# A change to a kernel

A Trainium2 kernel in Tile for eight cores. Each change is traced through the code before it is run; then its result is given, and at the end why.

## The inputs

From the reference program:

~~~python
kernel_name = 'mk_adaln_d1_jaxref_r8_e93e4c'
_drawn_inputs = setup_float32
def setup_float32(seed: int=0):
    np.random.seed(seed)
    _w = jnp.asarray
    def _L0_attn_setup():
        import jax, jax.numpy as jnp
        import numpy as np
        B, T, D = (4, 512, 128)
        EPS = 1e-06
        key = jax.random.key(0)
        ks = jax.random.split(key, 9)
        s = 0.02
        f32 = jnp.float32
        return {'x_seq': jax.random.normal(ks[0], (B, T, D), f32), 'W_q': jax.random.normal(ks[1], (D, D), f32) * s, 'b_q': jax.random.normal(ks[2], (D,), f32) * s, 'W_k': jax.random.normal(ks[3], (D, D), f32) * s, 'b_k': jax.random.normal(ks[4], (D,), f32) * s, 'W_v': jax.random.normal(ks[5], (D, D), f32) * s, 'b_v': jax.random.normal(ks[6], (D,), f32) * s, 'W_a': jax.random.normal(ks[7], (D, D), f32) * s, 'b_a': jax.random.normal(ks[8], (D,), f32) * s}
    _L0_attn_in = _L0_attn_setup()
    def _L0_ffn_setup():
        import jax, jax.numpy as jnp
        import numpy as np
        B, S, D, H, E, K = (4, 128, 128, 256, 8, 2)
        key = jax.random.key(0)
        ks = jax.random.split(key, 5)
        s = 0.02
        return {'x': jax.random.normal(ks[0], (B, S, D), jnp.float32), 'W1': jax.random.normal(ks[1], (E, H, D), jnp.float32) * s, 'b1': jnp.zeros((E, H), jnp.float32), 'W2': jax.random.normal(ks[2], (E, D, H), jnp.float32) * s, 'b2': jnp.zeros((E, D), jnp.float32), 'Wg': jax.random.normal(ks[3], (E, D), jnp.float32) * s, 'bg': jnp.zeros((E,), jnp.float32)}
    _L0_ffn_in = _L0_ffn_setup()
    _L0_c = _w((lambda *s: np.random.randn(*s).astype(np.float32) * 0.05)(16, 128))
    _L0_wmod = _w((lambda *s: np.random.randn(*s).astype(np.float32) * 0.05)(128, 6 * 128) * 128 ** (-0.5))
    _d = {'L0_attn_x_seq': _L0_attn_in['x_seq'], 'L0_attn_W_q': _L0_attn_in['W_q'], 'L0_attn_b_q': _L0_attn_in['b_q'], 'L0_attn_W_k': _L0_attn_in['W_k'], 'L0_attn_b_k': _L0_attn_in['b_k'], 'L0_attn_W_v': _L0_attn_in['W_v'], 'L0_attn_b_v': _L0_attn_in['b_v'], 'L0_attn_W_a': _L0_attn_in['W_a'], 'L0_attn_b_a': _L0_attn_in['b_a'], 'L0_ffn_W1': _L0_ffn_in['W1'], 'L0_ffn_b1': _L0_ffn_in['b1'], 'L0_ffn_W2': _L0_ffn_in['W2'], 'L0_ffn_b2': _L0_ffn_in['b2'], 'L0_ffn_Wg': _L0_ffn_in['Wg'], 'L0_ffn_bg': _L0_ffn_in['bg'], 'L0_c': _L0_c, 'L0_wmod': _L0_wmod}
    _x0 = _d['L0_attn_x_seq']
    _d['L0_attn_x_seq'] = jax.random.normal(jax.random.fold_in(jax.random.key(0), 1), (16, 256, 128), dtype=_x0.dtype)
    del _x0
    return _d
def setup_float32(seed=0):
    import zlib
    import numpy as np
    out = dict(_drawn_inputs(seed))
    spreads = {'L0_ffn_b1': (0.0, 0.8), 'L0_ffn_b2': (0.0, 0.456), 'L0_ffn_bg': (0.0, 0.717)}
    factors = {'L0_attn_W_q': 8.0,
     'L0_attn_b_q': 48.165,
     'L0_attn_W_k': 8.0,
     'L0_attn_b_k': 60.669,
     'L0_attn_W_v': 6.253,
     'L0_attn_b_v': 8.0,
     'L0_attn_W_a': 8.0,
     'L0_attn_b_a': 8.0,
     'L0_ffn_W1': 7.168,
     'L0_ffn_W2': 5.469,
     'L0_ffn_Wg': 3.318}
    for name, (base, spread) in spreads.items():
        noise = np.random.default_rng([zlib.crc32(name.encode()), seed]).standard_normal(out[name].shape)
        drawn = base * np.exp(spread * noise) if base else spread * noise
        out[name] = jnp.asarray(drawn.astype(out[name].dtype))
    for name, factor in factors.items():
        out[name] = (out[name] * factor).astype(out[name].dtype)
    return out
def setup_inputs():
    return {k: jnp.asarray(v).astype(jnp.bfloat16) for k, v in setup_float32(0).items()}
~~~

## The kernel

This version passes the check below.

~~~python
import concourse.bass as bass
import concourse.tile as tile
from concourse import mybir
from concourse.libnrt import ArmIdentity, get_dma_mask_from_physical
F32 = mybir.dt.float32
BF16 = mybir.dt.bfloat16
U32 = mybir.dt.uint32
ALU = mybir.AluOpType
ACT = mybir.ActivationFunctionType
CORES = ("core_a", "core_b", "hbm")
NARMS = 128
def input_shard_spec():
    return {
        "L0_attn_x_seq": (CORES, None, None),
        "L0_c": (CORES, None),
        "L0_ffn_W1": (CORES, None, None),
        "L0_ffn_W2": (CORES, None, None),
    }
def chip_ranks(arm):
    base = arm.logical - arm.logical % 8
    got = {}
    for k in range(NARMS):
        a = ArmIdentity(k, n=NARMS)
        if base <= a.logical < base + 8:
            got[a.logical - base] = a
    return got
def kernel(tc, ins, outs):
    nc = tc.nc
    E = mybir.EngineType
    with (
        tc.tile_pool(name="sb", bufs=1) as sb,
        tc.tile_pool(name="hp", bufs=4) as hp,
        tc.tile_pool(name="psm", bufs=4, space=bass.MemoryType.PSUM) as psm,
        tc.tile_pool(name="psw", bufs=2, space=bass.MemoryType.PSUM) as psw,
        tc.tile_pool(name="psa", bufs=1, space=bass.MemoryType.PSUM) as psa,
    ):
        with tc.manual_schedule(engines={E.PE, E.Activation, E.DVE, E.Pool}):
            emit(tc, nc, ins, outs[0], sb, hp, psm, psw, psa)
def emit(tc, nc, ins, out_d, sb, hp, psm, psw, psa):
    v, s, g, pe, sy = nc.vector, nc.scalar, nc.gpsimd, nc.tensor, nc.sync
    B = range(2)
    def pair(shape, dt, nm):
        return [sb.tile(shape, dt, name=f"{nm}{b}") for b in B]
    x = sb.tile([128, 2, 2, 128], BF16, name="x")
    cT = sb.tile([128, 2], BF16, name="cT")
    wmod = sb.tile([128, 768], BF16, name="wmod")
    wat = {n: sb.tile([128, 128], BF16, name="w" + n) for n in "akqv"}
    bat = {n: sb.tile([128, 1], BF16, name="b" + n) for n in "akqv"}
    w1 = sb.tile([128, 2, 128], BF16, name="w1")
    w2 = sb.tile([128, 256], BF16, name="w2")
    wg = sb.tile([128, 8], BF16, name="wg")
    b1 = sb.tile([128, 8, 2], BF16, name="b1")
    b2 = sb.tile([8, 128], BF16, name="b2")
    bgb = sb.tile([128, 8], BF16, name="bgb")
    sy.dma_start(out=x[:], in_=ins["L0_attn_x_seq"][:, :, :].rearrange("b (p j) d -> p b j d", j=2))
    sy.dma_start(out=cT[:], in_=ins["L0_c"][:, :].rearrange("b d -> d b"))
    sy.dma_start(out=wmod[:], in_=ins["L0_wmod"][:, :])
    for n in "akq":
        sy.dma_start(out=wat[n][:], in_=ins[f"L0_attn_W_{n}"][:, :])
    def bias(n):
        sy.dma_start(out=bat[n][:], in_=ins[f"L0_attn_b_{n}"][:].unsqueeze(1))
    bias("a")
    sy.dma_start(out=w1[:], in_=ins["L0_ffn_W1"][:, :, :].rearrange("e (p c) d -> p (e c) d", c=2))
    sy.dma_start(out=w2[:], in_=ins["L0_ffn_W2"][:, :, :].rearrange("e o h -> o (e h)"))
    bias("k")
    bias("q")
    sy.dma_start(out=wat["v"][:], in_=ins["L0_attn_W_v"][:, :])
    bias("v")
    sy.dma_start(out=wg[:], in_=ins["L0_ffn_Wg"][:, :].rearrange("e d -> d e"))
    sy.dma_start(out=bgb[:], in_=ins["L0_ffn_bg"][:].unsqueeze(0).to_broadcast([128, 8]))
    sy.dma_start(out=b1[:], in_=ins["L0_ffn_b1"][:, :].rearrange("e (p c) -> p e c", c=2))
    sy.dma_start(out=b2[:], in_=ins["L0_ffn_b2"][:, :])
    dz = sb.tile([128, 128], BF16, name="dz")
    v.memset(dz[:], 0.0)
    warm = sb.tile([1, 1], F32, name="warm")
    v.memset(warm[:], 1.0)
    s.activation(warm[:], warm[:], ACT.Sqrt)
    epst = sb.tile([128, 1], F32, name="epst")
    v.memset(epst[:], 1e-5)
    idb = sb.tile([128, 128], BF16, name="idb")
    g.memset(idb[:], 0.0)
    g.affine_select(out=idb[:], in_=idb[:], compare_op=ALU.not_equal, fill=1.0, base=0,
                    pattern=[[-1, 128]], channel_multiplier=1)
    einv = sb.tile([128, 2], F32, name="einv")
    v.memset(einv[:], 0.36787944117144233)
    mhalf = sb.tile([128, 2], F32, name="mhalf")
    v.memset(mhalf[:], -0.5)
    moda = sb.tile([128, 6, 2], F32, name="moda")
    v.memset(moda[:], 0.0)
    v.memset(moda[:, 1:5:3, :], 1.0)
    mask = sb.tile([128, 384], BF16, name="mask")
    v.memset(mask[:], 1.0)
    onesb = sb.tile([1, 128], BF16, name="onesb")
    v.memset(onesb[:], 1.0)
    ones128 = sb.tile([128, 128], F32, name="ones128")
    v.memset(ones128[:], 1.0)
    va = pair([128, 2, 129], BF16, "va")
    sc = pair([128, 512], BF16, "sc")
    every = pair([128, 8, 256], BF16, "every")
    wall = sb.tile([128, 8, 4, 128], BF16, name="wall")
    for b in B:
        v.memset(va[b][:, :, 128:129], 1.0)
        v.memset(sc[b][:, 0:128], 0.0)
    v.memset(every[0][:], 0.0)
    idf = sb.tile([128, 128], F32, name="idf")
    g.memset(idf[:], 0.0)
    g.affine_select(out=idf[:], in_=idf[:], compare_op=ALU.not_equal, fill=1.0, base=0,
                    pattern=[[-1, 128]], channel_multiplier=1)
    for o in (0, 128):
        g.affine_select(out=mask[:, o:o + 128], in_=mask[:, o:o + 128], compare_op=ALU.is_ge, fill=0.0,
                        base=0, pattern=[[1, 128]], channel_multiplier=-1)
    iot = sb.tile([128, 8], U32, name="iot")
    g.iota(iot[:], pattern=[[1, 8]], base=0, channel_multiplier=0)
    bank = psa.tile([128, 512], F32, name="bank", tag="a")
    def warm_pe(n):
        for _ in range(n):
            pe.matmul(bank[:, 256:384], lhsT=dz[:], rhs=dz[:], start=True, stop=True)
    def ln_tiles(nm):
        return (sb.tile([128, 2, 6], F32, name="st" + nm), sb.tile([128, 2, 2], F32, name="mv" + nm),
                sb.tile([128, 2], F32, name="rs" + nm))
    def bn(ln, src, j):
        v.bn_stats(ln[0][:, j, :], src[:, j, :])
    def aggr(ln):
        for j in B:
            v.bn_aggr(ln[1][:, j, :], ln[0][:, j, :])
    def rstd_pool(ln):
        v.tensor_scalar(ln[2][:], ln[1][:, :, 1], 1e-5, None, ALU.add)
        g.tensor_tensor(ln[2][:], ln[2][:], mhalf[:], ALU.pow)
    def ln_apply(dst, src, ln):
        for j in B:
            v.tensor_scalar(dst[:, j, :], src[:, j, :], ln[1][:, j, 0:1], ln[2][:, j:j + 1], ALU.subtract, ALU.mult)
    lnA = [ln_tiles(f"a{b}") for b in B]
    lnB = [ln_tiles(f"b{b}") for b in B]
    xn = pair([128, 2, 128], BF16, "xn")
    hT = pair([128, 256], BF16, "hT")
    A = pair([128, 256], F32, "A")
    kT = pair([128, 256], BF16, "kT")
    qT = pair([128, 256], BF16, "qT")
    G = pair([128, 256], F32, "G")
    wk = pair([128, 256], BF16, "wk")
    x2 = pair([128, 2, 128], F32, "x2")
    rd = pair([128, 2], F32, "rd")
    xm = pair([128, 2, 128], F32, "xm")
    h2b = pair([128, 256], BF16, "h2b")
    h2f = pair([128, 256], F32, "h2f")
    comb = pair([128, 2, 8], F32, "comb")
    combT = pair([8, 256], BF16, "combT")
    gbb = sb.tile([128, 2, 2, 128], F32, name="gbb")
    mod = sb.tile([128, 6, 2], F32, name="mod")
    wT = sb.tile([128, 3, 128], BF16, name="wT")
    wmine = sb.tile([128, 4, 128], BF16, name="wmine")
    wv = sb.tile([128, 256], BF16, name="wv")
    sg = sb.tile([128, 2], F32, name="sg")
    silu = sb.tile([128, 2], BF16, name="silu")
    ph, pa, pkq, psc, pn, ph2, pl = ([None, None] for _ in range(7))
    warm_pe(30)
    g.tensor_tensor(sg[:], einv[:], cT[:], ALU.pow)
    for j in B:
        bn(lnA[0], x[:, 0], j)
    aggr(lnA[0])
    s.activation(lnA[0][2][:], lnA[0][1][:, :, 1], ACT.Sqrt, bias=epst[:])
    s.activation(warm[:], warm[:], ACT.Sigmoid)
    v.tensor_scalar(sg[:], sg[:], 1.0, None, ALU.add)
    bn(lnA[1], x[:, 1], 0)
    v.reciprocal(sg[:], sg[:])
    v.reciprocal(lnA[0][2][:], lnA[0][2][:])
    v.tensor_tensor(silu[:], sg[:], cT[:], ALU.mult)
    pm = psa.tile([128, 6, 2], F32, name="pm", tag="s")
    for j in range(6):
        pe.matmul(pm[:, j, :], lhsT=wmod[:, j * 128:(j + 1) * 128], rhs=silu[:], start=True, stop=True)
    pw = psw.tile([128, 3, 128], BF16, name="pw", tag="w")
    for i, n in enumerate("akq"):
        pe.transpose(pw[:, i, :], wat[n][:], idb[:])
    s.activation(wT[:], pw[:], ACT.Copy)
    def lnT(b):
        ph[b] = psm.tile([128, 2, 128], BF16, name="ph", tag="m")
        for j in B:
            pe.transpose(ph[b][:, j, :], xn[b][:, j, :], idb[:])
    def hview(b):
        return hT[b][:].rearrange("d (p j) -> d j p", j=2)
    ln_apply(xn[0], x[:, 0], lnA[0])
    lnT(0)
    bn(lnA[1], x[:, 1], 1)
    v.tensor_tensor(mod[:], pm[:], moda[:], ALU.add)
    aggr(lnA[1])
    rstd_pool(lnA[1])
    v.tensor_scalar(hview(0), ph[0][:], mod[:, 1, 0:1], mod[:, 0, 0:1], ALU.mult, ALU.add)
    gate = sb.tile([128, 4, 2], F32, name="gate")
    sgn = sb.tile([128, 2, 2], F32, name="sgn")
    gm = sb.tile([128, 2, 2], F32, name="gm")
    dga = sb.tile([128, 2, 128], BF16, name="dga")
    dgb = sb.tile([128, 2, 2, 128], F32, name="dgb")
    gv = mod[:, 2::3, :]
    v.tensor_scalar(sgn[:], gv, 0.0, 2.0, ALU.is_ge, ALU.mult)
    v.scalar_tensor_tensor(gm[:], gv, -1.0, gv, ALU.mult, ALU.max)
    v.tensor_scalar(gm[:], gm[:], 0.25, None, ALU.max)
    v.scalar_tensor_tensor(gate[:, 0:2, :], sgn[:], -1.0, gm[:], ALU.add, ALU.mult)
    for b in B:
        v.tensor_scalar(dga[:, b, :], idb[:], gate[:, 0, b:b + 1], None, ALU.mult)
    bvb = sb.tile([128, 128], BF16, name="bvb")
    g.tensor_copy(bvb[:], bat["v"][:].to_broadcast([128, 128]))
    g.memset(every[1][:], 0.0)
    def proj_a(b):
        pa[b] = psm.tile([128, 256], F32, name="pa", tag="m")
        pe.matmul(pa[b][:], lhsT=wT[:, 0, :], rhs=hT[b][:], start=True, stop=True)
        s.activation(A[b][:], pa[b][:], ACT.Sigmoid, bias=bat["a"][:])
    def proj_kq(b):
        pkq[b] = psm.tile([128, 2, 256], F32, name="pkq", tag="m")
        for i in B:
            pe.matmul(pkq[b][:, i, :], lhsT=wT[:, 1 + i, :], rhs=hT[b][:], start=True, stop=True)
    def evac_k(b):
        s.activation(kT[b][:], pkq[b][:, 0, :], ACT.Relu, bias=bat["k"][:])
    def evac_q(b):
        s.activation(qT[b][:], pkq[b][:, 1, :], ACT.Relu, bias=bat["q"][:])
    def eps(b):
        v.tensor_scalar(A[b][:], A[b][:], 1e-6, None, ALU.add)
    def scan(b):
        rv = A[b][:, ::-1]
        v.tensor_tensor_scan(G[b][:, ::-1], rv, rv, 1.0, ALU.mult, ALU.bypass)
    def wkmul(b):
        v.tensor_tensor(wk[b][:], kT[b][:], G[b][:], ALU.mult)
    def scores(b):
        psc[b] = psm.tile([128, 384], F32, name="psc", tag="m")
        pe.matmul(psc[b][:, 0:128], lhsT=wk[b][:, 128:256], rhs=qT[b][:, 128:256], start=True, stop=True)
        pe.matmul(psc[b][:, 128:384], lhsT=wk[b][:, 0:128], rhs=qT[b][:], start=True, stop=True)
    def values(b):
        pv = psw.tile([128, 2, 128], F32, name="pv", tag="w")
        bs = slice(b * 128, (b + 1) * 128)
        for k in B:
            pe.matmul(pv[:, k, :], lhsT=hT[b][:, k * 128:(k + 1) * 128], rhs=wv[:, bs], start=True, stop=False)
            pe.matmul(pv[:, k, :], lhsT=bvb[:], rhs=dga[:, b, :], start=False, stop=True)
        s.activation(va[b][:, :, 0:128], pv[:], ACT.Copy)
    def masked(b):
        v.tensor_tensor(sc[b][:, 128:512], psc[b][:], mask[:], ALU.mult)
    def numer(b):
        pn[b] = psm.tile([128, 2, 129], F32, name="pn", tag="m")
        for j in B:
            pe.matmul(pn[b][:, j, :], lhsT=sc[b][:, 256 + j:512:2], rhs=va[b][:, 0, :], start=True, stop=False)
            pe.matmul(pn[b][:, j, :], lhsT=sc[b][:, j:256:2], rhs=va[b][:, 1, :], start=False, stop=True)
    def denom(b):
        v.tensor_scalar(rd[b][:], pn[b][:, :, 128], 1e-6, None, ALU.add)
        v.reciprocal(rd[b][:], rd[b][:])
    def resid(b, j):
        v.scalar_tensor_tensor(x2[b][:, j, :], pn[b][:, j, 0:128], rd[b][:, j:j + 1], x[:, b, j, :],
                               ALU.mult, ALU.add)
    def gate_rows():
        pgb = psa.tile([128, 4, 128], F32, name="pgb", tag="s")
        pe.matmul(pgb[:].rearrange("p i d -> p (i d)"), lhsT=ones128[:],
                  rhs=dgb[:].rearrange("p i b d -> p (i b d)"), start=True, stop=True)
        s.activation(gbb[:], pgb[:].rearrange("p (i b) d -> p i b d", i=2), ACT.Copy)
    def own_expert():
        pT = psw.tile([128, 4, 128], BF16, name="pT", tag="w")
        w2v = w2[:].rearrange("o (p c) -> o c p", c=2)
        for c in B:
            pe.transpose(pT[:, c, :], w1[:, c, :], idb[:])
            pe.transpose(pT[:, 2 + c, :], w2v[:, c, :], idb[:])
        v.tensor_copy(wmine[:], pT[:])
    def wv_fold():
        pwv = psw.tile([128, 256], F32, name="pwv", tag="w")
        pe.matmul(pwv[:], lhsT=wat["v"][:], rhs=dga[:].rearrange("p b d -> p (b d)"), start=True, stop=True)
        s.activation(wv[:], pwv[:], ACT.Copy)
    warm_pe(6)
    proj_a(0)
    proj_kq(0)
    evac_k(0)
    evac_q(0)
    wv_fold()
    ln_apply(xn[1], x[:, 1], lnA[1])
    warm_pe(6)
    lnT(1)
    s.activation(hview(1), ph[1][:], ACT.Identity, scale=mod[:, 1, 1:2], bias=mod[:, 0, 1:2])
    eps(0)
    scan(0)
    values(0)
    wkmul(0)
    own_expert()
    proj_a(1)
    proj_kq(1)
    scores(0)
    masked(0)
    warm_pe(6)
    v.reciprocal(gate[:, 2:4, :], gate[:, 0:2, :])
    with tc.collective(replica_groups=[list(range(8))], shared_outs=[wall[:]], sems=1) as cc:
        inc = cc.remote_dma_broadcast_einops(wall[:].rearrange("p e k d -> p e (k d)"),
                                             wmine[:].rearrange("p k d -> p (k d)"), remote_sem=cc.sems[0],
                                             repeat="R p f -> S p R f")
        g.tensor_scalar(A[1][:], A[1][:], 1e-6, None, ALU.add)
        for i in B:
            g.tensor_scalar(dgb[:, 1 - i, 0, :], idf[:], gate[:, 3 - 2 * i, 0:1], None, ALU.mult)
        numer(0)
        denom(0)
        evac_k(1)
        evac_q(1)
        resid(0, 0)
        resid(0, 1)
        bn(lnB[0], x2[0], 0)
        bn(lnB[0], x2[0], 1)
        aggr(lnB[0])
        rstd_pool(lnB[0])
        scan(1)
        wkmul(1)
        warm_pe(16)
        values(1)
        scores(1)
        warm_pe(8)
        for i in B:
            g.tensor_scalar(dgb[:, 1 - i, 1, :], idf[:], gate[:, 3 - 2 * i, 1:2], None, ALU.mult)
        cc.wait_inc(cc.sems[0], inc, acquire=[wall[:]])
    def ln2_tr(b):
        ph2[b] = psm.tile([128, 2, 128], F32, name="ph2", tag="m")
        for j in B:
            pe.transpose(ph2[b][:, j, :], xm[b][:, j, :], idf[:])
        h2v = ph2[b][:].rearrange("d j p -> d (j p)")
        if b == 0:
            s.activation(h2b[b][:], h2v, ACT.Identity, scale=mod[:, 4, b:b + 1], bias=mod[:, 3, b:b + 1])
            v.tensor_scalar(h2f[b][:], h2v, mod[:, 4, b:b + 1], mod[:, 3, b:b + 1], ALU.mult, ALU.add)
        else:
            s.activation(h2f[b][:], h2v, ACT.Identity, scale=mod[:, 4, b:b + 1], bias=mod[:, 3, b:b + 1])
            g.tensor_copy(h2b[b][:], h2f[b][:])
    wgT = sb.tile([128, 8], F32, name="wgT")
    b1f = sb.tile([128, 8, 2], F32, name="b1f")
    lg = pair([128, 2, 8], F32, "lg")
    mx = pair([128, 2, 8], F32, "mx")
    ix = pair([128, 2, 8], U32, "ix")
    dl = pair([128, 2, 2], F32, "dl")
    tw = pair([128, 2, 2], F32, "tw")
    eq = pair([128, 2, 2, 8], F32, "eq")
    def logits(b):
        pl[b] = psa.tile([128, 2, 8], F32, name="pl", tag="s")
        for j in (1, 0):
            pe.matmul(pl[b][:, j, :], lhsT=h2f[b][:, j * 128:(j + 1) * 128], rhs=wgT[:], start=True, stop=True)
    def top2(b):
        v.tensor_tensor(lg[b][:], pl[b][:], bgb[:].unsqueeze(1).to_broadcast([128, 2, 8]), ALU.add)
        for j in B:
            v.max(mx[b][:, j, :], lg[b][:, j, :])
        v.tensor_tensor(dl[b][:], mx[b][:, :, 0:2], mx[b][:, :, 0:2][:, :, ::-1], ALU.subtract)
        s.activation(tw[b][:], dl[b][:], ACT.Sigmoid)
        for j in B:
            v.max_index(ix[b][:, j, :], mx[b][:, j, :], lg[b][:, j, :])
        v.tensor_tensor(eq[b][:], iot[:].unsqueeze(1).unsqueeze(1).to_broadcast([128, 2, 2, 8]),
                        ix[b][:, :, 0:2].unsqueeze(3).to_broadcast([128, 2, 2, 8]), ALU.is_equal)
    def combine(b):
        v.tensor_tensor(eq[b][:], eq[b][:], tw[b][:].unsqueeze(3).to_broadcast([128, 2, 2, 8]), ALU.mult)
        v.tensor_tensor(comb[b][:], eq[b][:, :, 0, :], eq[b][:, :, 1, :], ALU.add)
    def combine_tr(b):
        pct = psa.tile([8, 256], F32, name="pct", tag="s")
        for j in B:
            pe.transpose(pct[:, j * 128:(j + 1) * 128], comb[b][:, j, :], idf[:])
        s.activation(combT[b][:], pct[:], ACT.Copy)
    mine = pair([128, 2, 128], BF16, "mine")
    x2g = pair([128, 2, 128], F32, "x2g")
    acc = [None, None]
    pz, he, py, pd = {}, {}, {}, {}
    ON_DVE = ((0, 1), (1, 1), (1, 3), (1, 5))
    def z(b, e):
        pz[b, e] = psm.tile([128, 2, 256], F32, name="pz", tag="m")
        for c in B:
            pe.matmul(pz[b, e][:, c, :], lhsT=wall[:, e, c, :], rhs=h2b[b][:], start=True, stop=True)
    def act(b, e):
        he[b, e] = hp.tile([128, 2, 256], BF16, name="he")
        for c in B:
            if (b, e) in ON_DVE:
                v.tensor_scalar(he[b, e][:, c, :], pz[b, e][:, c, :], b1f[:, e, c:c + 1], 0.0, ALU.add, ALU.max)
            else:
                s.activation(he[b, e][:, c, :], pz[b, e][:, c, :], ACT.Relu, bias=b1f[:, e, c:c + 1])
    def y(b, e):
        i = e % 2
        if i == 0:
            py[b, e // 2] = psw.tile([128, 2, 2, 128], F32, name="py", tag="w")
        for j in B:
            for c in B:
                pe.matmul(py[b, e // 2][:, i, j, :], lhsT=he[b, e][:, c, j * 128:(j + 1) * 128],
                          rhs=wall[:, e, 2 + c, :], start=(c == 0), stop=(c == 1))
    def scale(b, q):
        pd[b, q] = hp.tile([128, 2, 2, 128], BF16, name="pd")
        cv = comb[b][:, :, 2 * q:2 * q + 2].rearrange("p j e -> p e j")
        v.tensor_tensor(pd[b, q][:], py[b, q][:], cv.unsqueeze(3).to_broadcast([128, 2, 2, 128]), ALU.mult)
    def fold_x2(b):
        g.tensor_tensor(x2g[b][:], x2[b][:], gbb[:, 1, b:b + 1, :].to_broadcast([128, 2, 128]), ALU.mult)
    def acc_first(b):
        acc[b] = bank[:, 0:256].rearrange("p (j d) -> p j d", j=2)
        pe.matmul(acc[b].rearrange("p j d -> p (j d)"), lhsT=idf[:], rhs=x2g[b][:].rearrange("p j d -> p (j d)"),
                  start=True, stop=False)
        for j in B:
            pe.matmul(acc[b][:, j, :], lhsT=combT[b][:, j * 128:(j + 1) * 128], rhs=b2[:], start=False, stop=False)
    def acc_pd(b, q):
        for i in B:
            pe.matmul(acc[b].rearrange("p j d -> p (j d)"), lhsT=idb[:],
                      rhs=pd[b, q][:, i].rearrange("p j d -> p (j d)"), start=False, stop=(q == 3 and i == 1))
    def send(b):
        v.tensor_tensor(mine[b][:], acc[b], gbb[:, 0, b:b + 1, :].to_broadcast([128, 2, 128]), ALU.mult)
        with tc.collective(replica_groups=[list(range(8))], shared_outs=[every[b][:]], sems=1,
                           alternate_barrier_sems=True) as cc:
            recv = cc.sems[0]
            for arm in tc.SwitchCoreId([mybir.EngineType.Pool], n=NARMS):
                ranks = chip_ranks(arm)
                me = arm.logical % 8
                dst = ranks[0]
                if me == 0:
                    total = sum(bin(get_dma_mask_from_physical(ranks[r].pa.phys, dst.pa.phys)).count("1")
                                for r in range(1, 8))
                    cc.wait_entry_barrier(synchronizes=[every[b][:]])
                    cc.wait_inc(recv, total, acquire=[every[b][:]])
                else:
                    cc.remote_dma(every[b][:, me, :], mine[b][:].rearrange("p j d -> p (j d)"),
                                  remote_sem=recv, pid=dst.pa.pnc, routing_id=dst.pa.rid,
                                  dma_engine_mask=get_dma_mask_from_physical(arm.pa.phys, dst.pa.phys))
        ov = out_d[:, :, :].rearrange("(r b) (p j) d -> b p r (j d)", b=2, j=2)[b]
        sy.dma_start(out=ov[:, 1:8, :], in_=every[b][:, 1:8, :])
        sy.dma_start(out=ov[:, 0, :], in_=mine[b][:].rearrange("p j d -> p (j d)"))
    def ln_apply_pool(dst, src, ln):
        for j in B:
            g.tensor_scalar(dst[:, j, :], src[:, j, :], ln[1][:, j, 0:1], ln[2][:, j:j + 1], ALU.subtract, ALU.mult)
    ln_apply(xm[0], x2[0], lnB[0])
    ln2_tr(0)
    masked(1)
    for n in range(3):
        z(0, n)
    v.tensor_copy(b1f[:], b1[:])
    v.tensor_copy(wgT[:], wg[:])
    logits(0)
    act(0, 0)
    act(0, 1)
    numer(1)
    denom(1)
    top2(0)
    resid(1, 0)
    resid(1, 1)
    bn(lnB[1], x2[1], 0)
    combine(0)
    bn(lnB[1], x2[1], 1)
    aggr(lnB[1])
    rstd_pool(lnB[1])
    ln_apply_pool(xm[1], x2[1], lnB[1])
    act(0, 2)
    seq = [(b, e) for b in B for e in range(8)]
    for n, (b, e) in enumerate(seq):
        if n + 3 < 16:
            z(*seq[n + 3])
        y(b, e)
        if e % 2 == 1:
            scale(b, e // 2)
        if b == 0:
            if e == 0:
                gate_rows()
                combine_tr(0)
            if e == 2:
                fold_x2(0)
                ln2_tr(1)
                fold_x2(1)
            if e == 4:
                logits(1)
                top2(1)
                acc_first(0)
            if e == 5:
                combine(1)
                acc_pd(0, 0)
            if e == 6:
                combine_tr(1)
            if e == 7:
                acc_pd(0, 1)
        if n + 3 < 16:
            act(*seq[n + 3])
        if b == 1:
            if e == 0:
                acc_pd(0, 2)
            if e == 1:
                acc_pd(0, 3)
                send(0)
            if e == 3:
                acc_first(1)
                acc_pd(1, 0)
            if e == 5:
                acc_pd(1, 1)
    acc_pd(1, 2)
    acc_pd(1, 3)
    send(1)
~~~

## The check

Each version is built for the chip and then run in the instruction-level simulator with its race detector on. The run must end, and the outputs must be finite and agree with the reference within bounds. A version can fail by a data race, a semaphore race, a deadlock, NaN or inf, wrong values, a read of memory that it has not written, or a refusal by the build. The simulator fills memory that was never written with NaN and refuses most reads of bytes that still belong to an earlier tile. Tile gives a tile its slot at its first write; tiles of one tag take their slots in the order in which the code first writes them, while other ready work may be reordered; a deadlock over slots is found when the kernel is built.

## Change 1, to the kernel above

~~~diff
--- before.py
+++ after.py
@@ -103,14 +103,23 @@
         v.memset(sc[b][:, 0:128], 0.0)
     v.memset(every[0][:], 0.0)
     idf = sb.tile([128, 128], F32, name="idf")
-    g.memset(idf[:], 0.0)
-    g.affine_select(out=idf[:], in_=idf[:], compare_op=ALU.not_equal, fill=1.0, base=0,
-                    pattern=[[-1, 128]], channel_multiplier=1)
-    for o in (0, 128):
-        g.affine_select(out=mask[:, o:o + 128], in_=mask[:, o:o + 128], compare_op=ALU.is_ge, fill=0.0,
-                        base=0, pattern=[[1, 128]], channel_multiplier=-1)
     iot = sb.tile([128, 8], U32, name="iot")
-    g.iota(iot[:], pattern=[[1, 8]], base=0, channel_multiplier=0)
+    epsr = sb.tile([1, 2, 129], F32, name="epsr")
+    v.memset(epsr[:], 0.0)
+    v.memset(epsr[:, :, 128:129], 1e-6)
+    onesf = sb.tile([1, 128], F32, name="onesf")
+    v.memset(onesf[:], 1.0)
+    ebase = sb.tile([128, 2], F32, name="ebase")
+    v.memset(ebase[:], 2.718281828459045)
+    g.memset(every[1][:], 0.0)
+    def late_constants():
+        g.memset(idf[:], 0.0)
+        g.affine_select(out=idf[:], in_=idf[:], compare_op=ALU.not_equal, fill=1.0, base=0,
+                        pattern=[[-1, 128]], channel_multiplier=1)
+        for o in (0, 128):
+            g.affine_select(out=mask[:, o:o + 128], in_=mask[:, o:o + 128], compare_op=ALU.is_ge, fill=0.0,
+                            base=0, pattern=[[1, 128]], channel_multiplier=-1)
+        g.iota(iot[:], pattern=[[1, 8]], base=0, channel_multiplier=0)
     bank = psa.tile([128, 512], F32, name="bank", tag="a")
     def warm_pe(n):
         for _ in range(n):
@@ -129,6 +138,11 @@
     def ln_apply(dst, src, ln):
         for j in B:
             v.tensor_scalar(dst[:, j, :], src[:, j, :], ln[1][:, j, 0:1], ln[2][:, j:j + 1], ALU.subtract, ALU.mult)
+    def ln_apply_pool(dst, src, ln):
+        for j in B:
+            g.tensor_scalar(dst[:, j, :], src[:, j, :], ln[1][:, j, 0:1], ln[2][:, j:j + 1], ALU.subtract, ALU.mult)
+    def rstd_act(ln):
+        s.activation(ln[2][:], ln[1][:, :, 1], ACT.Sqrt, bias=epst[:])
     lnA = [ln_tiles(f"a{b}") for b in B]
     lnB = [ln_tiles(f"b{b}") for b in B]
     xn = pair([128, 2, 128], BF16, "xn")
@@ -155,6 +169,7 @@
     ph, pa, pkq, psc, pn, ph2, pl = ([None, None] for _ in range(7))
     warm_pe(30)
     g.tensor_tensor(sg[:], einv[:], cT[:], ALU.pow)
+    late_constants()
     for j in B:
         bn(lnA[0], x[:, 0], j)
     aggr(lnA[0])
@@ -197,9 +212,6 @@
     v.scalar_tensor_tensor(gate[:, 0:2, :], sgn[:], -1.0, gm[:], ALU.add, ALU.mult)
     for b in B:
         v.tensor_scalar(dga[:, b, :], idb[:], gate[:, 0, b:b + 1], None, ALU.mult)
-    bvb = sb.tile([128, 128], BF16, name="bvb")
-    g.tensor_copy(bvb[:], bat["v"][:].to_broadcast([128, 128]))
-    g.memset(every[1][:], 0.0)
     def proj_a(b):
         pa[b] = psm.tile([128, 256], F32, name="pa", tag="m")
         pe.matmul(pa[b][:], lhsT=wT[:, 0, :], rhs=hT[b][:], start=True, stop=True)
@@ -228,18 +240,20 @@
         bs = slice(b * 128, (b + 1) * 128)
         for k in B:
             pe.matmul(pv[:, k, :], lhsT=hT[b][:, k * 128:(k + 1) * 128], rhs=wv[:, bs], start=True, stop=False)
-            pe.matmul(pv[:, k, :], lhsT=bvb[:], rhs=dga[:, b, :], start=False, stop=True)
+            pe.matmul(pv[:, k, :], lhsT=bat["v"][:].to_broadcast([128, 128]), rhs=dga[:, b, :], start=False, stop=True)
         s.activation(va[b][:, :, 0:128], pv[:], ACT.Copy)
     def masked(b):
         v.tensor_tensor(sc[b][:, 128:512], psc[b][:], mask[:], ALU.mult)
+    def numer_eps(b):
+        pn[b] = psm.tile([128, 2, 129], F32, name="pn", tag="m")
+        pe.matmul(pn[b][:].rearrange("p j d -> p (j d)"), lhsT=onesf[:], rhs=epsr[:].rearrange("p j d -> p (j d)"),
+                  start=True, stop=False)
     def numer(b):
-        pn[b] = psm.tile([128, 2, 129], F32, name="pn", tag="m")
-        for j in B:
-            pe.matmul(pn[b][:, j, :], lhsT=sc[b][:, 256 + j:512:2], rhs=va[b][:, 0, :], start=True, stop=False)
-            pe.matmul(pn[b][:, j, :], lhsT=sc[b][:, j:256:2], rhs=va[b][:, 1, :], start=False, stop=True)
+        for j in B:
+            pe.matmul(pn[b][:, j, :], lhsT=sc[b][:, 256 + j:512:2], rhs=va[b][:, 0, :], start=False, stop=False)
+            pe.matmul(pn[b][:, j, :], lhsT=sc[b][:, j:256:2], rhs=va[b][:, 1, :], start=False, stop=(j == 1))
     def denom(b):
-        v.tensor_scalar(rd[b][:], pn[b][:, :, 128], 1e-6, None, ALU.add)
-        v.reciprocal(rd[b][:], rd[b][:])
+        v.reciprocal(rd[b][:], pn[b][:, :, 128])
     def resid(b, j):
         v.scalar_tensor_tensor(x2[b][:, j, :], pn[b][:, j, 0:128], rd[b][:, j:j + 1], x[:, b, j, :],
                                ALU.mult, ALU.add)
@@ -259,52 +273,52 @@
         pwv = psw.tile([128, 256], F32, name="pwv", tag="w")
         pe.matmul(pwv[:], lhsT=wat["v"][:], rhs=dga[:].rearrange("p b d -> p (b d)"), start=True, stop=True)
         s.activation(wv[:], pwv[:], ACT.Copy)
-    warm_pe(6)
+    warm_pe(5)
     proj_a(0)
     proj_kq(0)
     evac_k(0)
     evac_q(0)
     wv_fold()
-    ln_apply(xn[1], x[:, 1], lnA[1])
-    warm_pe(6)
+    ln_apply_pool(xn[1], x[:, 1], lnA[1])
+    eps(0)
+    scan(0)
+    warm_pe(4)
+    wkmul(0)
+    own_expert()
+    numer_eps(0)
+    values(0)
+    v.reciprocal(gate[:, 2:4, :], gate[:, 0:2, :])
     lnT(1)
     s.activation(hview(1), ph[1][:], ACT.Identity, scale=mod[:, 1, 1:2], bias=mod[:, 0, 1:2])
-    eps(0)
-    scan(0)
-    values(0)
-    wkmul(0)
-    own_expert()
+    scores(0)
+    masked(0)
     proj_a(1)
     proj_kq(1)
-    scores(0)
-    masked(0)
-    warm_pe(6)
-    v.reciprocal(gate[:, 2:4, :], gate[:, 0:2, :])
     with tc.collective(replica_groups=[list(range(8))], shared_outs=[wall[:]], sems=1) as cc:
         inc = cc.remote_dma_broadcast_einops(wall[:].rearrange("p e k d -> p e (k d)"),
                                              wmine[:].rearrange("p k d -> p (k d)"), remote_sem=cc.sems[0],
                                              repeat="R p f -> S p R f")
+        for i in B:
+            g.tensor_scalar(dgb[:, 1 - i, 0, :], idf[:], gate[:, 3 - 2 * i, 0:1], None, ALU.mult)
         g.tensor_scalar(A[1][:], A[1][:], 1e-6, None, ALU.add)
         for i in B:
-            g.tensor_scalar(dgb[:, 1 - i, 0, :], idf[:], gate[:, 3 - 2 * i, 0:1], None, ALU.mult)
+            g.tensor_scalar(dgb[:, 1 - i, 1, :], idf[:], gate[:, 3 - 2 * i, 1:2], None, ALU.mult)
         numer(0)
-        denom(0)
         evac_k(1)
         evac_q(1)
+        denom(0)
         resid(0, 0)
         resid(0, 1)
         bn(lnB[0], x2[0], 0)
         bn(lnB[0], x2[0], 1)
         aggr(lnB[0])
-        rstd_pool(lnB[0])
+        values(1)
+        s.activation(warm[:], warm[:], ACT.Sqrt)
+        rstd_act(lnB[0])
         scan(1)
-        wkmul(1)
-        warm_pe(16)
-        values(1)
-        scores(1)
-        warm_pe(8)
-        for i in B:
-            g.tensor_scalar(dgb[:, 1 - i, 1, :], idf[:], gate[:, 3 - 2 * i, 1:2], None, ALU.mult)
+        warm_pe(6)
+        gate_rows()
+        warm_pe(6)
         cc.wait_inc(cc.sems[0], inc, acquire=[wall[:]])
     def ln2_tr(b):
         ph2[b] = psm.tile([128, 2, 128], F32, name="ph2", tag="m")
@@ -322,24 +336,29 @@
     lg = pair([128, 2, 8], F32, "lg")
     mx = pair([128, 2, 8], F32, "mx")
     ix = pair([128, 2, 8], U32, "ix")
-    dl = pair([128, 2, 2], F32, "dl")
+    dl = pair([128, 2], F32, "dl")
+    ex = pair([128, 2], F32, "ex")
     tw = pair([128, 2, 2], F32, "tw")
     eq = pair([128, 2, 2, 8], F32, "eq")
     def logits(b):
         pl[b] = psa.tile([128, 2, 8], F32, name="pl", tag="s")
         for j in (1, 0):
             pe.matmul(pl[b][:, j, :], lhsT=h2f[b][:, j * 128:(j + 1) * 128], rhs=wgT[:], start=True, stop=True)
-    def top2(b):
+    def top2a(b):
         v.tensor_tensor(lg[b][:], pl[b][:], bgb[:].unsqueeze(1).to_broadcast([128, 2, 8]), ALU.add)
         for j in B:
             v.max(mx[b][:, j, :], lg[b][:, j, :])
-        v.tensor_tensor(dl[b][:], mx[b][:, :, 0:2], mx[b][:, :, 0:2][:, :, ::-1], ALU.subtract)
-        s.activation(tw[b][:], dl[b][:], ACT.Sigmoid)
+        v.tensor_tensor(dl[b][:], mx[b][:, :, 1], mx[b][:, :, 0], ALU.subtract)
+        g.tensor_tensor(ex[b][:], ebase[:], dl[b][:], ALU.pow)
         for j in B:
             v.max_index(ix[b][:, j, :], mx[b][:, j, :], lg[b][:, j, :])
+    def top2b(b):
         v.tensor_tensor(eq[b][:], iot[:].unsqueeze(1).unsqueeze(1).to_broadcast([128, 2, 2, 8]),
                         ix[b][:, :, 0:2].unsqueeze(3).to_broadcast([128, 2, 2, 8]), ALU.is_equal)
     def combine(b):
+        v.tensor_scalar(tw[b][:, :, 0], ex[b][:], 1.0, None, ALU.add)
+        v.reciprocal(tw[b][:, :, 0], tw[b][:, :, 0])
+        v.tensor_tensor(tw[b][:, :, 1], tw[b][:, :, 0], ex[b][:], ALU.mult)
         v.tensor_tensor(eq[b][:], eq[b][:], tw[b][:].unsqueeze(3).to_broadcast([128, 2, 2, 8]), ALU.mult)
         v.tensor_tensor(comb[b][:], eq[b][:, :, 0, :], eq[b][:, :, 1, :], ALU.add)
     def combine_tr(b):
@@ -351,7 +370,7 @@
     x2g = pair([128, 2, 128], F32, "x2g")
     acc = [None, None]
     pz, he, py, pd = {}, {}, {}, {}
-    ON_DVE = ((0, 1), (1, 1), (1, 3), (1, 5))
+    ON_DVE = ((1, 1), (1, 3), (1, 5))
     def z(b, e):
         pz[b, e] = psm.tile([128, 2, 256], F32, name="pz", tag="m")
         for c in B:
@@ -408,31 +427,34 @@
         ov = out_d[:, :, :].rearrange("(r b) (p j) d -> b p r (j d)", b=2, j=2)[b]
         sy.dma_start(out=ov[:, 1:8, :], in_=every[b][:, 1:8, :])
         sy.dma_start(out=ov[:, 0, :], in_=mine[b][:].rearrange("p j d -> p (j d)"))
-    def ln_apply_pool(dst, src, ln):
-        for j in B:
-            g.tensor_scalar(dst[:, j, :], src[:, j, :], ln[1][:, j, 0:1], ln[2][:, j:j + 1], ALU.subtract, ALU.mult)
+    v.reciprocal(lnB[0][2][:], lnB[0][2][:])
     ln_apply(xm[0], x2[0], lnB[0])
     ln2_tr(0)
+    wkmul(1)
+    scores(1)
     masked(1)
-    for n in range(3):
+    warm_pe(4)
+    numer_eps(1)
+    for n in range(2):
         z(0, n)
-    v.tensor_copy(b1f[:], b1[:])
-    v.tensor_copy(wgT[:], wg[:])
-    logits(0)
     act(0, 0)
     act(0, 1)
+    v.tensor_copy(wgT[:], wg[:])
+    v.tensor_copy(b1f[:], b1[:])
     numer(1)
+    logits(0)
+    z(0, 2)
     denom(1)
-    top2(0)
     resid(1, 0)
     resid(1, 1)
+    top2a(0)
     bn(lnB[1], x2[1], 0)
+    bn(lnB[1], x2[1], 1)
+    top2b(0)
+    aggr(lnB[1])
+    rstd_act(lnB[1])
+    act(0, 2)
     combine(0)
-    bn(lnB[1], x2[1], 1)
-    aggr(lnB[1])
-    rstd_pool(lnB[1])
-    ln_apply_pool(xm[1], x2[1], lnB[1])
-    act(0, 2)
     seq = [(b, e) for b in B for e in range(8)]
     for n, (b, e) in enumerate(seq):
         if n + 3 < 16:
@@ -441,24 +463,27 @@
         if e % 2 == 1:
             scale(b, e // 2)
         if b == 0:
-            if e == 0:
-                gate_rows()
-                combine_tr(0)
+            if e == 1:
+                fold_x2(0)
+                v.reciprocal(lnB[1][2][:], lnB[1][2][:])
+                ln_apply(xm[1], x2[1], lnB[1])
             if e == 2:
-                fold_x2(0)
                 ln2_tr(1)
                 fold_x2(1)
+            if e == 3:
+                combine_tr(0)
             if e == 4:
                 logits(1)
-                top2(1)
+                top2a(1)
                 acc_first(0)
             if e == 5:
-                combine(1)
+                top2b(1)
                 acc_pd(0, 0)
             if e == 6:
+                combine(1)
+                acc_pd(0, 1)
+            if e == 7:
                 combine_tr(1)
-            if e == 7:
-                acc_pd(0, 1)
         if n + 3 < 16:
             act(*seq[n + 3])
         if b == 1:
~~~

### Trace

1. The diff, hunk by hunk.
 - Pool constants move into `late_constants()` (idf, mask, iot). `epsr` [1,2,129], `onesf` [1,128] and `ebase` [128,2] are new. The memset of `every[1]` moves up.
 - `ln_apply_pool` is defined earlier, and `rstd_act` is new.
 - `late_constants()` is called after the pow into `sg`.
 - `bvb` is dropped, and `values` uses a broadcast of `bat["v"]` as lhsT.
 - `numer_eps` opens `pn` (tag m) with an epsilon matmul. `numer` accumulates onto it, and `denom` is one reciprocal.
 - The order before the collective changes: own_expert, numer_eps, values, lnT(1), scores(0), proj(1).
 - Inside the collective, all of `dgb`, then `values(1)`, `rstd_act(lnB[0])` and `gate_rows` (tag s).
 - `top2` splits in two, with weights through `ex`. `dl` becomes [128,2].
 - `ON_DVE` loses (0, 1).
 - The section after the collective is reordered: wkmul(1), scores(1), z, act, the `wgT` and `b1f` copies, numer(1), logits(0).
 - Steps inside the expert loop move.

2. Moved constants. `idf` is first read by the `dgb` scalings on Pool, mask by `masked(0)`, and iot by `top2b(0)`. `late_constants()` is emitted before all three, and `v.memset(mask[:], 1.0)` comes before it. `every[1]` is zeroed long before `send(1)`. These close.

3. Does the broadcast lhsT carry the right data? `bat["v"][:].to_broadcast([128, 128])` is a bf16 SBUF operand with 128 partitions and step 0 along the free dimension. It gives lhsT[p, m] = b_v[p], which is exactly what `bvb` held. The Trainium skill's TensorE page puts fast weight load's column step between -1,023 and 1,024, so 0 lies inside. It is written by the `bias("v")` DMA. Closed.

4. Does the `pn` accumulation still hold? `numer_eps` writes 2·129 = 258 fp32 = 1032 bytes with `start=True`, within one 2 KiB bank. By the PSUM page this clears the bank's bits and sets those of 258 columns in all four quadrants. The four matmuls of `numer` have `start=False`, so they add: columns 0..127 start at 0, and column 128 at 1e-6. Neither j restarts the bank. `stop` is set only for j=1; the page says `last_mm` has no effect. `denom` then reads a [128,2] PSUM view with the epsilon already included. The value agrees with the old code.

5. Slots of tag m (4). First writes run ph0, pa0, pkq0, pn0, ph1, psc0, pa1, pkq1. pn0 stays held until `resid(0, 1)`, which needs `numer(0)`, emitted after pkq1 on PE. Could pkq1 need pn0's slot? At pkq1 the holders that could remain are pn0, ph1, psc0 and pa1. ph1 is released by the `hview(1)` activation, and psc0 by `masked(0)`. Both are emitted earlier and do not depend on pkq1. Slots come from a free pool, so ph1's serves. Later, ph2_0, psc1, pn1, pz00, pz01 and pz02 follow: at pz02, the live ones are pn1, pz00 and pz01, and psc1's slot is free once `masked(1)` has read it. No cycle.

6. Tags w and s. For w: pw, pwv, pT, pv0, pv1, then py. Each earlier one is read by an Act copy or the `wmine` copy emitted before its slot is needed. For s (one slot): pm, pgb, pl0, pct0, pl1, pct1. The readers are `mod`, `gbb`, `top2a(0)`, `combT[0]`, `top2a(1)`, each emitted before the next writer. Closed.

7. `gate_rows` in the collective reads all of `dgb`. Trips i=0 and i=1 write `dgb[:, 1, 0]` and `dgb[:, 0, 0]`, then `[:, 1, 1]` and `[:, 0, 1]`, from `gate` rows 3 and 1. All four quarters are written before it, and the reciprocal into rows 2:4 precedes the collective. Closed.

8. Router weights. `dl` = m2 − m1 ≤ 0, `ex` = e^dl, tw0 = 1/(1+ex), tw1 = ex·tw0: the same pair as the sigmoid. The Pool pow uses SBUF operands only. `combine(0)` follows `top2a(0)` and `top2b(0)`. `combine(1)` at e=6 precedes `scale(1, 0)`. Closed.

9. Second LayerNorm. `rstd_act` gives sqrt(var+1e-5). The reciprocal for b=0 stands before `ln_apply(xm[0], ...)`, and for b=1 at e=1, before `ln_apply(xm[1], ...)`. `epst` holds 1e-5. Closed.

10. The reordered section after the collective, with each moved read checked for its writer. `act(0, 0)` runs, because (0, 0) is not in `ON_DVE`, `s.activation(he[b, e][:, c, :], pz[b, e][:, c, :], ACT.Relu, bias=b1f[:, e, c:c + 1])`. It reads `b1f[:, 0, 0:1]` at c=0 and `b1f[:, 0, 1:2]` at c=1. `act(0, 1)`, now also on Act, reads `b1f[:, 1, 0:1]` and `b1f[:, 1, 1:2]`. Who has written `b1f` by then? The DMA fills `b1`, a separate bf16 tile. The only writer of `b1f` in the file is `v.tensor_copy(b1f[:], b1[:])`, and the new text has it after both calls:
 `act(0, 0)`, `act(0, 1)`, `v.tensor_copy(wgT[:], wg[:])`, `v.tensor_copy(b1f[:], b1[:])`.
 Before the change the copy stood ahead of `act(0, 0)`.

11. Could dependency tracking turn the order round? Tile derives read-after-write edges from accesses already traced. When `act(0, 0)` is traced, `b1f` has no write at all, so no edge from the copy to the activation exists. The copy traced later can only be ordered after the reads, as a write-after-read. Nor does `b1f` have a slot yet, since a slot comes with the first write. So four bias columns are read from a tile nobody has written, on every core and in every schedule. The suspicion stands.

12. Other moved reads. `wgT` is copied before `logits(0)`. `act(0, 2)` and every later act come after the `b1f` copy. In the loop, `fold_x2(0)` at e=1 follows `gbb`. `combine_tr(0)` at e=3 precedes `acc_first(0)` at e=4. `acc_pd(0, 1)` at e=6 follows `scale(0, 1)` at e=3. pd has four slots, and pd(1,0) reuses pd(0,0) after `acc_pd(0, 0)`. These close.

13. Weighing. The PSUM accumulation, slots, collectives and router arithmetic close. One fault remains and does not depend on timing: `act(0, 0)` and `act(0, 1)` use `b1f` as bias before its single write. NaN from unfilled memory would be a consequence; the first thing met is the read of the unwritten tile itself. The forecast is a failure by a read of memory never written.

Verdict before the run: it reads memory that it has not written, or goes out of bounds (chance of passing: 3 in 100).

### Result

The version read memory that it had not written, or went out of bounds.

~~~text
concourse.bass_interp.WorkerFailure: Worker process crashed during simulation: 1 (exit code 1), 3 (exit code 1), 4 (exit code 1), 5 (exit code 1), 6 (exit code 1), 8 (exit code 1)
Worker 1 raised RuntimeError: Attempt to read data for sbuf tensor b1f_426 (id: 98) accessed memory that's uninitialized
(The other workers' errors are in this exception's `raised`, and on stderr.)
~~~

## Trying a fix

Steps 10 and 11 found this fault: the uninitialized sbuf tensor `b1f_426` (id 98) in worker 1's message is `b1f`, read as bias by `act(0, 0)` before its only write. The repair puts that copy ahead of both early activations; `wgT` already precedes `logits(0)`.

~~~diff
--- before.py
+++ after.py
@@ -438,8 +438,8 @@
     for n in range(2):
         z(0, n)
+    v.tensor_copy(b1f[:], b1[:])
     act(0, 0)
     act(0, 1)
     v.tensor_copy(wgT[:], wg[:])
-    v.tensor_copy(b1f[:], b1[:])
     numer(1)
     logits(0)
~~~

The copy writes all 16 columns of `b1f` before any activation is traced, so the bias reads gain a true dependency. It needs only the `b1` load and adds no tile or slot demand. At `z(0, 2)` tag m holds `pn1`, `pz00` and `pz01`, leaving one of four slots. The remaining risk is a later fault hidden by the crash, above all in the new epsilon accumulation or the router arithmetic; both close on recount, so a pass is likely. Chance of passing: 90 in 100.

The patched version passed the check.

The run confirms that emitting the `b1f` copy before `act(0, 0)` and `act(0, 1)` removes the unwritten read and that nothing later fails the check; the patched version was not run on a chip. It cures the fault and gives up no part of the change except the late place of that copy, on which both activations now wait. Ahead of `ln_apply(xm[0], x2[0], lnB[0])` would serve too. The epsilon and router hunks were not tested alone. One sentence of the try is too wide: the copy is traced before every activation that reads `b1f`, not before any activation at all, since many others, such as those of `evac_k` and `ln2_tr(0)`, are traced earlier.

## Why change 1 failed

The deciding rule is that of Tile's dependency tracking, and the first run bears it out: a read depends only on writes emitted before it, so a copy traced later can only be placed behind the read. In the original kernel `v.tensor_copy(b1f[:], b1[:])` stood before `act(0, 0)`, and that protected it.

A chip would be harmed too, by the code: for b = 0, the biases of experts 0 and 1 would be whatever bytes lay in that SBUF (not run).

The trace in hindsight. The forecast was right, by the true cause. Step 10 decided it by asking who writes `b1f` before `act(0, 0)`, and step 11 closed the way out through dependency tracking; both hold. The failing version got through its build, where a deadlock over slots would have been found, so the slot orders of steps 5 and 6 were already answered there; its run ended at the read and does not settle the values. The patched version keeps the `pn` accumulation, the broadcast lhsT and the router weights, so its pass answers those for the simulator only. No second fault showed.

To carry over. When a change reorders a consumer and whatever fills its operand tile, find what writes the bytes that the consumer reads and check that those writes are emitted before the read. Where a cast or copy fills the tile, the DMA into its source tile does not count.
